# A change to a kernel

A Trainium2 kernel in raw Bass. Each change is traced through the code before it is run; then its result is given, and at the end why.

## The inputs

From the reference program:

~~~python
kernel_name = 'mk_gnn_preln_d1_gnn_r64_d209f4'
_drawn_inputs = setup_inputs
def setup_inputs(seed: int=0):
    np.random.seed(seed)
    _w = jnp.asarray
    def _rec_inputs():
        import jax
        import jax.numpy as jnp
        _gk = jax.random.key(seed)
        x = -0.0001126 + 1 * jax.random.normal(jax.random.fold_in(_gk, 1), (50000, 256), jnp.float32)
        src = jax.random.randint(jax.random.fold_in(_gk, 2), (12500,), 0, 50000, jnp.int32)
        dst = jax.random.randint(jax.random.fold_in(_gk, 3), (12500,), 0, 50000, jnp.int32)
        _o = jnp.argsort(dst, stable=True)
        src = src[_o]
        dst = dst[_o]
        edge_type_8 = jax.random.randint(jax.random.fold_in(_gk, 12), (12500,), 0, 8, jnp.int32)
        return (x, src, dst, edge_type_8)
    x, src, dst, edge_type_8 = _rec_inputs()
    def _L0_gnn_setup():
        import jax, jax.numpy as jnp
        import numpy as np
        N = 30000
        E = 9375
        FIN = 256
        FOUT = 256
        R = 8
        key = jax.random.key(seed)
        ks = jax.random.split(key, 6)
        x = jax.random.normal(ks[0], (N, FIN), dtype=jnp.float32)
        W = jax.random.normal(ks[1], (R, FIN, FOUT), dtype=jnp.float32) * (1.0 / np.sqrt(FIN))
        W_root = jax.random.normal(ks[2], (FIN, FOUT), dtype=jnp.float32) * (1.0 / np.sqrt(FIN))
        bias = jax.random.normal(ks[3], (FOUT,), dtype=jnp.float32) * 0.01
        edge_index = jax.random.randint(ks[4], (2, E), 0, N, dtype=jnp.int64)
        edge_type = jax.random.randint(ks[5], (E,), 0, R, dtype=jnp.int64)
        return {'x': x, 'W': W, 'W_root': W_root, 'bias': bias, 'edge_index': edge_index, 'edge_type': edge_type}
    _L0_gnn_all = _L0_gnn_setup()
    _L0_gnn_in = {k: v for k, v in _L0_gnn_all.items() if k in ('W', 'W_root', 'bias')}
    del _L0_gnn_all
    return {'x': x, 'src': src, 'dst': dst, 'edge_type_8': edge_type_8, 'L0_gnn_W': _L0_gnn_in['W'], 'L0_gnn_W_root': _L0_gnn_in['W_root'], 'L0_gnn_bias': _L0_gnn_in['bias']}
def setup_inputs(seed=0):
    import zlib
    import numpy as np
    out = dict(_drawn_inputs(seed))
    spreads = {}
    factors = {'L0_gnn_bias': 8.0}
    for name, (base, spread) in spreads.items():
        noise = np.random.default_rng([zlib.crc32(name.encode()), seed]).standard_normal(out[name].shape)
        drawn = base * np.exp(spread * noise) if base else spread * noise
        out[name] = jnp.asarray(drawn.astype(out[name].dtype))
    for name, factor in factors.items():
        out[name] = (out[name] * factor).astype(out[name].dtype)
    return out
~~~

## The kernel

This version passes the check below. Parts that the changes do not touch are left out, as marked.

~~~python
from contextlib import ExitStack
import concourse.bass as bass
from concourse import mybir
F32 = mybir.dt.float32
F32R = mybir.dt.float32r
BF16 = mybir.dt.bfloat16
I32 = mybir.dt.int32
ALU = mybir.AluOpType
ACT = mybir.ActivationFunctionType
AX_X = mybir.AxisListType.X
P = 128
UNROLL = 4
DENSE, PAIRS = 4, 2
SLOTS = 4
EDGE = 3
BIG = 1 << 20
EPS = 1e-05
SORT_BLOCKS = 9
SORT, LINK, MSG, BRIDGE, AGG, ROOT = range(6)
EDGES = (MSG, AGG)
SPLIT = {LINK: (0, 1), MSG: (0, 1), BRIDGE: (0, 1), AGG: (0, 1), ROOT: (0, 1)}
def cdiv(a, b):
    return -(-a // b)
def wait(eng, sem, value):
    if not isinstance(value, int) or value > 0:
        eng.wait_ge(sem, value)
class Plan:
    def __init__(self, n, f, e, r):
        self.N, self.F, self.E, self.R = n, f, e, r
        self.GROUP = P * DENSE
        self.STEPS = cdiv(n, self.GROUP)
        self.BLOCK = P - 1
        self.BLOCKS = cdiv(e, self.BLOCK)
        self.TILES = (e + r * (P - 1)) // P
        assert self.TILES % EDGE == 0 and self.BLOCKS % EDGE == 0 and self.BLOCKS % SORT_BLOCKS == 0
        lengths = [self.BLOCKS // SORT_BLOCKS, 4, self.TILES // EDGE, 1, self.BLOCKS // EDGE]
        lengths.append(self.STEPS - sum(lengths))
        assert min(lengths) > 0
        self.first = [sum(lengths[:k]) for k in range(len(lengths) + 1)]
        self.split0 = [sum(n * self.splits_in(k) for k, n in enumerate(lengths[:kind])) for kind in range(len(lengths))]
        self.job0 = [sum(n * self.jobs_in(k) for k, n in enumerate(lengths[:kind])) for kind in range(len(lengths))]
    def kind(self, s):
        return max(k for k in (SORT, LINK, MSG, BRIDGE, AGG, ROOT) if self.first[k] <= s)
    def jobs_in(self, kind):
        return EDGE + PAIRS if kind in EDGES else PAIRS
    def split(self, kind, pair):
        return pair is not None and kind in SPLIT and pair in SPLIT[kind]
    def splits_in(self, kind):
        return sum(self.split(kind, pair) for pair in range(PAIRS))
    def count(self, slot, kinds, before):
        return sum(1 for s in range(before) if s % UNROLL == slot and self.kind(s) in kinds)
class Step:
    def __init__(self, plan, base, turn=None):
        self.plan, self.base, self.turn = plan, base, turn
        self.slot = base % UNROLL
        self.kind = plan.kind(base)
        self.next_kind = plan.kind(base + 1)
    def lin(self, a, c):
        return a * self.base + c if self.turn is None else self.turn * (a * UNROLL) + (a * self.base + c)
    def nth(self, a=1, c=0):
        return self.lin(a, c - a * self.plan.first[self.kind])
    def use(self, scale, c, kinds=range(6)):
        n = self.plan.count(self.slot, kinds, self.base)
        return scale * n + c if self.turn is None else self.turn * scale + (scale * n + c)
    def jobs(self):
        order = [(0, None), (None, 0), (1, None), (None, 1), (None, 2)] if self.kind in EDGES else [(0, None), (1, None)]
        first = Step(self.plan, self.base)
        return [(pos, pair, edge, first.job(pos) % SLOTS) for pos, (pair, edge) in enumerate(order)]
    def job(self, pos, c=0):
        return self.nth(self.plan.jobs_in(self.kind), self.plan.job0[self.kind] + pos + c)
    def last_job(self, c=0):
        return self.job(self.plan.jobs_in(self.kind) - 1, c)
    def nth_split(self, pair, c=0):
        before = sum(self.plan.split(self.kind, q) for q in range(pair))
        return self.nth(self.plan.splits_in(self.kind), self.plan.split0[self.kind] + before + c)
    def back(self, pos, k):
        st = self
        while pos < k:
            if st.turn is None and st.base == 0:
                return None
            st, pos = st.after(-1), pos + len(st.after(-1).jobs())
        return st, pos - k
    def tiles(self):
        return DENSE + EDGE if self.kind in EDGES else DENSE
    def after(self, k):
        return Step(self.plan, self.base + k, self.turn)
def run_steps(eng, plan, body, ends=None):
    for a, b in zip(plan.first[:-1], plan.first[1:]):
        if b <= (ends or plan.STEPS):
            head = a + UNROLL + (b - a) % UNROLL
            turns = (b - UNROLL - head) // UNROLL
            if turns < 2:
                head, turns = b, 0
            for s in range(a, head):
                body(Step(plan, s))
            if turns:
                with eng.Fori(0, turns) as turn:
                    for c in range(UNROLL):
                        body(Step(plan, head + c, turn))
            for s in range(head + UNROLL * turns, b):
                body(Step(plan, s))
def build(nc, x, src, dst, etype, W, W_root, bias, out):
    N, F = x.shape
    R = W.shape[0]
    E = src.shape[0]
    KC = F // P
    pl = Plan(N, F, E, R)
    BLOCK, BLOCKS, TILES, STEPS = pl.BLOCK, pl.BLOCKS, pl.TILES, pl.STEPS
    MSG0, AGG0, ROOT0 = (pl.first[k] for k in (MSG, AGG, ROOT))
    SORT_RING = 2 * SORT_BLOCKS
    COLS = TILES + BLOCKS
    TEVEN = TILES + TILES % 2
    LASTROW = N - pl.GROUP
    PAD = N + 10000
    assert F == 2 * P and PAD + 1 < (1 << 16) and TILES <= P and BLOCKS <= P
    ctx = ExitStack()
    with ctx:
        def sb(name, shape, dt=F32):
            return ctx.enter_context(nc.sbuf_tensor(name, shape, dt))
        early = ExitStack()
        def pre(name, shape, dt=F32):
            return early.enter_context(nc.sbuf_tensor(name, shape, dt))
        def ps(name, shape, dt=F32):
            return ctx.enter_context(nc.psum_tensor(name, shape, dt))
        def sem(name):
            return ctx.enter_context(nc.semaphore(name))
        msgs = nc.dram_tensor("msgs", [TILES * P, F], F32, kind="Internal").ap()
# ... lines 128 to 141 left out
        wcol = sb("wcol", [P, TILES])
        tile_type_i = sb("tile_type_i", [1, TILES], I32)
        need_i = sb("need_i", [1, 2, BLOCKS], I32)
        xin = [sb(f"xin{u}", [P, DENSE, F]) for u in range(UNROLL)]
# ... lines 146 to 182 left out
        types_i = pre("types_i", [P, R], I32)
        types = pre("types", [P, R])
        total = pre("total", [P, 8, R])
        total_i = pre("total_i", [P, 2, R], I32)
# ... lines 187 to 212 left out
        psP = ps("psP", [P, 512])
# ... lines 214 to 225 left out
        s_gidx = sem("s_gidx")
        s_types = sem("s_types")
        s_need = sem("s_need")
        s_eps = sem("s_eps")
# ... lines 230 to 257 left out
        def node_rows(t, st):
            if st.turn is None:
                r0 = min(st.base * pl.GROUP, LASTROW)
                v = t[r0:r0 + pl.GROUP, :]
            else:
                v = t[bass.ds(st.lin(pl.GROUP, 0), pl.GROUP), :]
            return v.rearrange("(p j) f -> p (j f)", p=P)
        def flat(t):
            return t[:, :, :].rearrange("p a b -> p (a b)")
        @block.sync
        def _(sp):
            LAST = BLOCKS - 1
            TAIL = E - (BLOCK * LAST - 1)
            sp.wait_ge(s_fill, 3)
            n_list = 0
            for row, lst, width in ((rowd_i, dst, P + 1), (rows_i, src, P), (rowt_i, etype, P)):
                body = bass.AP(tensor=lst.tensor, offset=BLOCK - 1, ap=[[BLOCK, LAST - 1], [1, width]])
                sp.dma_start(row[1:LAST, 0:width], body).then_inc(s_list, 16)
                sp.dma_start(row[0:1, 1:width],
# ... lines 277 to 282 left out
            for u in range(UNROLL):
                sp.dma_start(flat(xin[u]), node_rows(x, Step(pl, u))).then_inc(x_in[u], 16)
            for k in range(KC):
                sp.dma_start(wr_sb[:, k, :], W_root[k * P:(k + 1) * P, :]).then_inc(s_w, 16)
                sp.dma_start(w_sb[:, k * R * F:(k + 1) * R * F].rearrange("p (r o) -> p r o", r=R),
                             W[:, k * P:(k + 1) * P, :].rearrange("r p o -> p r o")).then_inc(s_w, 16)
            def relay(st):
                sp.wait_ge(x_out[st.slot], st.use(16, 16))
                sp.sem_inc(rows_out, 1)
            def body(st):
                u = st.slot
                pos = 2 if st.kind in EDGES else 1
                sp.wait_ge(fin, st.job(pos, 1))
                last = st.turn is None and st.base == STEPS - 1
                if last:
                    relay(st.after(-1))
                sp.dma_start(node_rows(out, st), flat(xout[u % 2])).then_inc(x_out[u], 16)
                if st.turn is not None or st.base + UNROLL < STEPS:
                    sp.dma_start(flat(xin[u]), node_rows(x, st.after(UNROLL))).then_inc(x_in[u], 16)
                if st.kind == MSG:
                    sp.wait_ge(fin, st.job(4, 1))
                    sp.dma_start(msgs[bass.ds(st.nth(EDGE * P), EDGE * P), :].rearrange("(k p) f -> p k f", k=EDGE),
                                 mbuf[u][:, :, :]).then_inc(m_out[u], 16)
                if not last and not (st.turn is None and st.base == 0):
                    relay(st.after(-1))
            run_steps(sp, pl, body)
            relay(Step(pl, STEPS - 1))
        @block.gpsimd
        def _(pool):
# ... lines 312 to 332 left out
            def slot_indices(slot, cols):
                nc.gpsimd.tensor_copy(slot[:, :], cols).then_inc(idx_ready, 1)
            def gather_x(st):
                u = st.slot
                for k in range(EDGE):
                    nc.gpsimd.indirect_dma_start(
                        out=xg[u][:, k, :], out_offset=None, in_=x[:, :],
                        in_offset=bass.IndirectOffsetOnAxis(ap=gslot[u][:, k:k + 1], axis=0)).then_inc(g_in[u], 16)
            def gather_m(st):
                u = st.slot
                for k in range(EDGE):
                    nc.gpsimd.indirect_dma_start(
                        out=mbuf[u][:, k, :], out_offset=None, in_=msgs[:, :],
                        in_offset=bass.IndirectOffsetOnAxis(ap=mslot[u][:, k:k + 1], axis=0)).then_inc(m_in[u], 16)
            order = [("x", s) for s in range(MSG0, MSG0 + UNROLL)]
            for s in range(MSG0, ROOT0):
                if pl.kind(s + UNROLL) in EDGES:
                    order.append(("x", s + UNROLL))
                if s + 1 == pl.first[MSG + 1]:
                    order += [("m", t) for t in range(AGG0, AGG0 + UNROLL)]
                if s >= AGG0 and s + UNROLL < ROOT0:
                    order.append(("m", s + UNROLL))
            def copies(rows, st):
                n = order.index((rows, st.base)) + 1
                return n if st.turn is None else st.turn * (UNROLL * (2 if st.kind == AGG else 1)) + n
            def edge_cols(st):
                return bass.ds(st.nth(EDGE, 0 if st.kind == MSG else TILES), EDGE)
            def fetch_x(st):
                slot_indices(gslot[st.slot], gidx[:, edge_cols(st)])
                if st.kind == AGG:
                    nc.gpsimd.tensor_copy(eslot[st.slot][:, :], cole[:, bass.ds(st.nth(EDGE), EDGE)]).then_inc(e_slot, 1)
                pool.wait_ge(idx_ready, copies("x", st))
                pool.sem_inc(fetches, 1)
                gather_x(st)
            def fetch_m(st):
                slot_indices(mslot[st.slot], midx[:, bass.ds(st.nth(EDGE), EDGE)])
                pool.wait_ge(idx_ready, copies("m", st))
                pool.sem_inc(fetches, 1)
                gather_m(st)
            pool.wait_ge(s_gidx, 1)
            for s in range(MSG0, MSG0 + UNROLL):
                fetch_x(Step(pl, s))
            def body(st):
                nxt = st.after(UNROLL)
                if st.kind < MSG:
                    return
                if nxt.kind in EDGES:
                    pool.wait_ge(fin, st.last_job(1))
                    fetch_x(nxt)
                if st.turn is None and st.base + 1 == pl.first[MSG + 1]:
                    for u in range(UNROLL):
                        pool.wait_ge(m_out[u], 16 * pl.count(u, (MSG,), STEPS))
                    for s in range(AGG0, AGG0 + UNROLL):
                        fetch_m(Step(pl, s))
                if st.kind == AGG and nxt.kind == AGG:
                    fetch_m(nxt)
            run_steps(pool, pl, body, ends=ROOT0)
            pool.wait_ge(s_need, 1)
            for b in range(BLOCKS):
                if b % EDGE == 0:
                    pool.wait_ge(fin, Step(pl, AGG0 + b // EDGE).last_job(1))
                steps_needed = nc.gpsimd.value_load(need_i[0:1, 1, b:b + 1], min_val=1, max_val=STEPS)
                pool.wait_ge(rows_out, steps_needed)
                pool.sem_inc(fetches, 1)
                nc.gpsimd.indirect_dma_start(
                    out=out[:, :], out_offset=bass.IndirectOffsetOnAxis(ap=oidx[:, b:b + 1], axis=0),
                    in_=orow[:, b, :], in_offset=None, bounds_check=N - 1, oob_is_err=False).then_inc(s_scat, 16)
            pool.wait_ge(s_scat, 16 * BLOCKS)
        @block.scalar
        def _(act):
            act.wait_ge(s_eps, 1)
            def deviations(st):
                n = st.tiles()
                act.wait_ge(stats, st.lin(1, 1))
                nc.scalar.activation(std[:, 0:n], mv[:, 0:n, 1], ACT.Sqrt, bias=eps[:, 0:1]).then_inc(std_ready, 1)
            def norm(st, j):
                pos, pair, edge, v = j
                u = st.slot
                if pos == 0:
                    act.wait_ge(ln_ready, st.lin(1, 1))
                wait(act, turned, st.job(pos, 1 - SLOTS))
                if pair is None:
                    t = DENSE + edge
                    ins = nc.scalar.activation(h[v][:, 0, :], xg[u][:, edge, :], ACT.Relu,
                                               scale=rstd[u][:, t:t + 1], bias=nmean[u][:, t:t + 1])
                else:
                    for c in range(2):
                        t = 2 * pair + c
                        ins = nc.scalar.activation(h[v][:, c, :], xin[u][:, t, :], ACT.Relu,
                                                   scale=rstd[u][:, t:t + 1], bias=nmean[u][:, t:t + 1])
                ins.then_inc(normed, 1)
            def evacuate(st, j):
                pos, pair, edge, v = j
                act.wait_ge(turned, st.job(pos, 1))
                wait(act, prods, st.job(pos, 1 - SLOTS))
                n = KC if pair is None else 2 * KC
                into = hT_a if pl.split(st.kind, pair) else hT
                nc.scalar.activation(into[v][:, 0:n, :], psT[v % 2][:, 0:n, :], ACT.Copy).then_inc(hT_ready, 1)
            def body(st):
                jobs, left = st.jobs(), STEPS if st.turn is not None else STEPS - st.base
                for i, j in enumerate(jobs):
                    evacuate(st, j)
                    if i + 2 < len(jobs):
                        norm(st, jobs[i + 2])
                    elif left > 1:
                        nxt = st.after(1)
                        norm(nxt, nxt.jobs()[i + 2 - len(jobs)])
                if left > 2:
                    deviations(st.after(2))
            act.wait_ge(s_w, 16 * 2 * KC)
            nc.scalar.activation(wr_a[:, :, :], wr_sb[:, :, :], ACT.Copy).then_inc(wa_ready, 1)
            for s in range(2):
                deviations(Step(pl, s))
                if s == 0:
                    for j in Step(pl, 0).jobs()[:2]:
                        norm(Step(pl, 0), j)
            run_steps(act, pl, body)
        @block.vector
        def _(dve):
            chain = [0]
            def link(ins):
                chain[0] += 1
                ins.then_inc(s_c, 1)
                dve.wait_ge(s_c, chain[0])
            V = nc.vector
            pe_done = [0]
            def from_pe():
                pe_done[0] += 1
                dve.wait_ge(s_pp, pe_done[0])
            def to_pe(ins):
                ins.then_inc(s_pv, 1)
            def bn(st, tiles):
                u = st.slot
                for t in tiles:
                    if t == 0:
                        dve.wait_ge(x_in[u], st.use(16, 16))
                    if t == DENSE:
                        dve.wait_ge(g_in[u], st.use(16 * EDGE, 16 * EDGE, EDGES))
                    tile = xin[u][:, t, :] if t < DENSE else xg[u][:, t - DENSE, :]
                    ins = V.bn_stats(raw[:, t, :], tile)
                return ins
            def aggregate(st):
                n = st.tiles()
                for t in range(n):
                    ins = V.bn_aggr(mv[:, t, :], raw[:, t, :])
                ins.then_inc(stats, 1)
            def scales(st):
                u, n = st.slot, st.tiles()
                dve.wait_ge(std_ready, st.lin(1, 1))
                V.reciprocal(rstd[u][:, 0:n], std[:, 0:n]).then_inc(inv_ready, 1)
                dve.wait_ge(inv_ready, st.lin(1, 1))
                ins = V.scalar_tensor_tensor(out=nmean[u][:, 0:n], in0=mv[:, 0:n, 0], scalar=-1.0,
                                             in1=rstd[u][:, 0:n], op0=ALU.mult, op1=ALU.mult)
                if st.kind == AGG:
                    ins.then_inc(nm_ready, 1)
                    dve.wait_ge(nm_ready, st.nth(1, 1))
                    V.memset(rstd[u][0:1, DENSE:DENSE + EDGE], 0.0)
                    ins = V.memset(nmean[u][0:1, DENSE:DENSE + EDGE], 0.0)
                ins.then_inc(ln_ready, 1)
            def statistics(s):
                bn(Step(pl, s), range(DENSE)).then_inc(bn_raw, 1)
                dve.wait_ge(bn_raw, s + 1)
                aggregate(Step(pl, s))
            dve.wait_ge(s_pool, 9)
            link(V.tensor_copy(iota_f[:, :], iota_i[:, :]))
            link(V.tensor_copy(types[:, :], types_i[:, :]))
            dve.wait_ge(s_list, 16 * 9)
            link(V.tensor_copy(rowd[:, :], rowd_i[:, :]))
# ... lines 501 to 507 left out
            link(V.memset(rowo[:, 0:1], float(BIG)))
            link(V.tensor_scalar(rowg[:, :], rowd[:, 0:P], float(N - 1), None, ALU.min))
            link(V.scalar_tensor_tensor(out=rowk[:, :], in0=rowt[:, :], scalar=65536.0, in1=rowd[:, 0:P],
                                        op0=ALU.mult, op1=ALU.add))
            link(V.tensor_scalar(rowk[:, :], rowk[:, :], 1.0, None, ALU.add))
            tb = rowt[:, 1:P].rearrange("b (a j) -> b a j", a=1).broadcast_to([BLOCKS, R, BLOCK])
            yb = types[0:BLOCKS, :].rearrange("b (r a) -> b r a", a=1).broadcast_to([BLOCKS, R, BLOCK])
            link(V.tensor_tensor(onehot[:, :, :], tb, yb, ALU.is_equal))
            link(V.tensor_tensor_scan(flat(rank), flat(notfirst), flat(onehot), 0.0, ALU.mult, ALU.add))
# ... lines 517 to 535 left out
            statistics(0)
            scales(Step(pl, 0))
            from_pe()
            link(V.tensor_scalar(total[:, 1, :], psP[:, 16:16 + R], float(P - 1), None, ALU.add))
# ... lines 540 to 567 left out
            def one_hot_tiles(b):
                wait(dve, s_perm, b - SORT_RING + 1)
                for c, val in enumerate((cols_, colk)):
                    ins = V.tensor_scalar(tiles2[:, b % SORT_RING, c, :], iota_f[:, 0:TEVEN], colq[:, b:b + 1],
                                          val[:, b:b + 1], ALU.is_equal, ALU.mult)
                ins.then_inc(s_tile, 1)
            def take_keys():
                dve.wait_ge(s_perm, BLOCKS)
                V.tensor_copy(gidx[:, 0:TILES], psR[:, 0:TILES]).then_inc(s_gidx, 1)
                to_pe(V.tensor_copy(keyc[:, :], psR[:, TEVEN:TEVEN + TILES]))
                qb = iota_f[0:1, 0:TILES].rearrange("a (r q) -> a r q", r=1).broadcast_to([1, R - 1, TILES])
                eb = total[0:1, 3, 0:R - 1].rearrange("a (r q) -> a r q", q=1).broadcast_to([1, R - 1, TILES])
                link(V.tensor_tensor(begun[:, :, :], qb, eb, ALU.is_ge))
                link(V.tensor_reduce(tile_type[:, :], begun[:, :, :].rearrange("a r q -> a q r"), AX_X, ALU.add))
                V.tensor_copy(tile_type_i[:, :], tile_type[:, :]).then_inc(s_types, 1)
            def run_lengths():
                from_pe()
                link(V.tensor_copy(keyr[:, :], psP[0:TILES, 0:P]))
                link(V.memset(same[:, :], 0.0))
                link(V.tensor_tensor(same[:, 1:P], keyr[:, 1:P], keyr[:, 0:P - 1], ALU.is_equal))
                link(V.tensor_tensor_scan(runf[:, :], same[:, 0:P], ones[0:TILES, :], 0.0, ALU.mult, ALU.add))
                link(V.tensor_scalar(gate[:, :], same[:, 1:P + 1], -1.0, 1.0, ALU.mult, ALU.add))
                link(V.tensor_tensor(gate[:, :], gate[:, :], runf[:, :], ALU.mult))
                link(V.tensor_tensor_scan(runt[:, ::-1], same[:, P:0:-1], gate[:, ::-1], 0.0, ALU.mult, ALU.add))
                to_pe(V.tensor_copy(same[:, 0:1], same[:, 0:1]))
            def join_runs():
# ... lines 594 to 596 left out
                T = TILES
# ... lines 598 to 612 left out
            def run_weights():
                from_pe()
                link(V.tensor_copy(carryc[:, :], psP[0:TILES, 0:2]))
                for key_col, c in ((0, 0), (P - 1, 1)):
                    link(V.tensor_scalar(gate[:, :], keyr[:, :], keyr[:, key_col:key_col + 1], carryc[:, c:c + 1],
                                         ALU.is_equal, ALU.mult))
                    link(V.tensor_tensor(runt[:, :], runt[:, :], gate[:, :], ALU.add))
                link(V.tensor_scalar(runt[:, :], runt[:, :], 1.0, None, ALU.max))
                to_pe(V.reciprocal(runf[:, :], runt[:, :]))
            def take_weights():
                from_pe()
                link(V.tensor_copy(wcol[:, :], psP[:, 0:TILES]))
            def steps_needed():
                from_pe()
                link(V.tensor_copy(need[:, 0, :], psP[0:1, 0:BLOCKS]))
                link(V.tensor_copy(need_i[:, 0, :], need[:, 0, :]))
                link(V.tensor_scalar(need_i[:, 1, :], need_i[:, 0, :], 9, None, ALU.arith_shift_right))
                link(V.tensor_scalar(need[:, 0, :], need[:, 0, :], float(LASTROW), None, ALU.is_ge))
                link(V.tensor_copy(need[:, 1, :], need_i[:, 1, :]))
                link(V.tensor_tensor(need[:, 1, :], need[:, 1, :], need[:, 0, :], ALU.add))
                link(V.tensor_scalar(need[:, 1, :], need[:, 1, :], 1.0, float(STEPS), ALU.add, ALU.min))
                V.tensor_copy(need_i[:, 1, :], need[:, 1, :]).then_inc(s_need, 1)
            links = (take_keys, run_lengths, join_runs, run_weights)
            def select(st):
                u = st.slot
                dve.wait_ge(spread, st.nth(1, 1))
                d = cold[:, bass.ds(st.nth(EDGE), EDGE)].rearrange("p (k a) -> p k a", a=1).broadcast_to([P, EDGE, P])
                V.tensor_tensor(smat[u % 2][:, :, :], psR[:, 0:EDGE * P].rearrange("p (k e) -> p k e", k=EDGE), d,
                                ALU.is_equal).then_inc(s_ready, 1)
            def split(st, j):
                pos, pair, edge, v = j
                if pl.split(st.kind, pair):
                    dve.wait_ge(hT_ready, st.job(pos, 1))
                    wait(dve, prods, st.job(pos, 1 - SLOTS))
                    V.tensor_tensor(hT_b[v % 2][:, :, :], psT[v % 2][:, :, :], hT_a[v][:, :, :].bitcast(F32),
                                    ALU.subtract).then_inc(hb_ready, 1)
            def finish(st, j):
                nxt, p = (st, j[0] + 1) if j[0] + 1 < len(st.jobs()) else (st.after(1), 0)
                if not (st.turn is None and st.base == STEPS - 1 and p == 0):
                    split(nxt, nxt.jobs()[p])
                pos, pair, edge, v = j
                u = st.slot
                dve.wait_ge(prods, st.job(pos, 1))
                if pair is not None:
                    if pair == 0:
                        if not (st.turn is None and st.base < 2):
                            old = st.after(-2)
                            dve.wait_ge(x_out[old.slot], old.use(16, 16))
                    V.scalar_tensor_tensor(out=xout[u % 2][:, 2 * pair:2 * pair + 2, :], in0=psO[v][:, :, :],
                                           scalar=0.0, in1=xin[u][:, 2 * pair:2 * pair + 2, :],
                                           op0=ALU.max, op1=ALU.add).then_inc(fin, 1)
                elif st.kind == MSG:
                    if edge == 0:
                        wait(dve, m_out[u], st.use(16, 0, (MSG,)))
                    V.tensor_scalar(mbuf[u][:, edge, :], psO[v][:, 0, :],
                                    wcol[:, bass.ds(st.nth(EDGE, edge), 1)], None, ALU.mult).then_inc(fin, 1)
                else:
                    nxt = st if edge + 1 < EDGE else st.after(1)
                    k = (edge + 1) % EDGE
                    if not (st.turn is None and st.base == ROOT0 - 1 and edge == EDGE - 1):
                        if k == 0:
                            dve.wait_ge(m_in[nxt.slot], nxt.use(16 * EDGE, 16 * EDGE, (AGG,)))
                        V.tensor_copy(mbuf[nxt.slot][0:1, k, :], psO[v][0:1, 0, :]).then_inc(carry, 1)
                    V.scalar_tensor_tensor(out=orow[:, bass.ds(st.nth(EDGE, edge), 1), :]
                                           .rearrange("p a f -> p (a f)"), in0=psO[v][:, 0, :],
                                           scalar=0.0, in1=xg[u][:, edge, :],
                                           op0=ALU.max, op1=ALU.add).then_inc(fin, 1)
            def body(st):
                jobs, left = st.jobs(), STEPS if st.turn is not None else STEPS - st.base
                nxt, far = st.after(1), st.after(2)
                if st.turn is None and st.base == AGG0:
                    dve.wait_ge(m_in[st.slot], 16 * EDGE)
                    V.memset(mbuf[st.slot][0:1, 0, :], 0.0).then_inc(carry, 1)
                if left > 1:
                    scales(nxt)
                more = range(DENSE, far.tiles()) if left > 2 else ()
                if st.kind not in EDGES:
                    sort = (range((st.base + 1) * SORT_BLOCKS, min((st.base + 2) * SORT_BLOCKS, BLOCKS))
                            if st.kind == SORT else ())
                    for b in sort[:SORT_BLOCKS // 2]:
                        one_hot_tiles(b)
                    if left > 2:
                        ins = bn(far, range(0, DENSE))
                        if more:
                            ins = bn(far, more)
                        ins.then_inc(bn_raw, 1)
                        dve.wait_ge(bn_raw, far.lin(1, 1))
                    finish(st, jobs[0])
                    if left > 2:
                        aggregate(far)
                    if st.kind == LINK:
                        links[st.nth()]()
                    for b in sort[SORT_BLOCKS // 2:]:
                        one_hot_tiles(b)
                    finish(st, jobs[1])
                    if nxt.kind == AGG:
                        select(nxt)
                    if st.kind == BRIDGE and st.nth() == 0:
                        steps_needed()
                    return
                finish(st, jobs[0])
                if st.turn is None and st.base == MSG0:
                    take_weights()
                ins = bn(far, range(0, DENSE))
                finish(st, jobs[1])
                if nxt.kind == AGG:
                    select(nxt)
                if more:
                    ins = bn(far, more)
                ins.then_inc(bn_raw, 1)
                dve.wait_ge(bn_raw, far.lin(1, 1))
                finish(st, jobs[2])
                aggregate(far)
                finish(st, jobs[3])
                finish(st, jobs[4])
            for b in range(SORT_BLOCKS):
                one_hot_tiles(b)
            statistics(1)
            dve.wait_ge(wa_ready, 1)
            V.tensor_tensor(wr_b[:, :, :], wr_sb[:, :, :], wr_a[:, :, :].bitcast(F32), ALU.subtract).then_inc(wb_ready, 1)
            run_steps(dve, pl, body)
        @block.tensor
        def _(pe):
            MM = nc.tensor.matmul
            ready = [0]
            def from_dve():
                ready[0] += 1
                pe.wait_ge(s_pv, ready[0])
            pe.wait_ge(s_pool, 9)
            from_dve()
            rowtot = total[0:BLOCKS, 0, :]
            MM(psP[0:BLOCKS, 0:R], upper[0:BLOCKS, 0:BLOCKS], rowtot, start=True, stop=True)
            MM(psP[:, 16:16 + R], ones[0:BLOCKS, :], rowtot, start=True, stop=True).then_inc(s_pp, 1)
            from_dve()
            for i, row in enumerate((rowd, rowe, rows, rowk, rowpf[:, 0, :], rowpf[:, 1, :], rowg, rowp, rowo)):
                if i >= 2:
                    from_dve()
                nc.tensor.transpose(turned_rows[i % 2][:, 0:BLOCKS], row[:, 0:P], ident[0:BLOCKS, 0:BLOCKS]).then_inc(s_pp, 1)
            from_dve()
            from_dve()
            def permute(b):
                pe.wait_ge(s_lane, b + 1)
                pe.wait_ge(s_tile, b + 1)
                MM(psR[:, 0:2 * TEVEN], lanes[:, b % SORT_RING, :],
                   tiles2[:, b % SORT_RING, :, :].rearrange("p a q -> p (a q)"),
                   start=(b == 0), stop=(b == BLOCKS - 1)).then_inc(s_perm, 1)
            def turn_keys():
                from_dve()
                nc.tensor.transpose(psP[0:TILES, 0:P], keyc[:, :], ident[:, :]).then_inc(s_pp, 1)
            def turn_ends():
                from_dve()
                for c, col in enumerate((keyr[:, 0:1], keyr[:, P - 1:P], runf[:, P - 1:P], runt[:, 0:1])):
                    ins = nc.tensor.transpose(psR[0:1, c * TILES:(c + 1) * TILES], col, ident[0:TILES, 0:TILES])
                ins.then_inc(s_pp, 1)
            def turn_carries():
                from_dve()
                for c in range(2):
                    ins = MM(psP[0:TILES, c:c + 1], link_row[:, 4 + c, 0:TILES], ones[0:1, 0:1], start=True, stop=True)
                ins.then_inc(s_pp, 1)
            def turn_weights():
                from_dve()
                nc.tensor.transpose(psP[:, 0:TILES], runf[:, :], ident[0:TILES, 0:TILES]).then_inc(s_pp, 1)
            def turn_last_dst():
                nc.tensor.transpose(psP[0:1, 0:BLOCKS], rowd[:, P - 1:P],
                                    ident[0:BLOCKS, 0:BLOCKS]).then_inc(s_pp, 1)
            links = (turn_keys, turn_ends, turn_carries, turn_weights)
            pe.wait_ge(s_w, 16 * 2 * KC)
            def turn(st, j):
                pos, pair, edge, v = j
                pe.wait_ge(normed, st.job(pos, 1))
                wait(pe, hT_ready, st.job(pos, 1 - 2))
                before = st.back(pos, 2)
                if before:
                    step, p = before
                    pair_before = step.jobs()[p][1]
                    if pl.split(step.kind, pair_before):
                        pe.wait_ge(hb_ready, step.nth_split(pair_before, 1))
                for t in range(1 if pair is None else 2):
                    for k in range(KC):
                        ins = nc.tensor.transpose(psT[v % 2][:, t * KC + k, :], h[v][:, t, k * P:(k + 1) * P], ident[:, :])
                ins.then_inc(turned, 1)
            def spread_dst(st):
                if not (st.turn is None and st.base == AGG0):
                    pe.wait_ge(s_ready, st.nth())
                pe.wait_ge(e_slot, st.nth(1, 1))
                for k in range(EDGE):
                    e = eslot[st.slot][:, k:k + 1]
                    ins = nc.tensor.transpose(psR[:, k * P:(k + 1) * P], e.broadcast_to([P, P]), ident[:, :])
                ins.then_inc(spread, 1)
            def product(st, j):
                pos, pair, edge, v = j
                if pair is None and st.kind == MSG:
                    if st.turn is None and st.base == MSG0 and edge == 0:
                        pe.wait_ge(s_types, 1)
                    r = nc.tensor.value_load(tile_type_i[0:1, bass.ds(st.nth(EDGE, edge), 1)], min_val=0, max_val=R - 1)
                pe.wait_ge(hT_ready, st.job(pos, 1))
                wait(pe, fin, st.job(pos, 1 - SLOTS))
                if pair is not None:
                    MM(psO[v][:, :, :].rearrange("p a f -> p (a f)"), ones3[:, :],
                       bias_rows[:, :, :].rearrange("p a f -> p (a f)"), start=True, stop=False, skip_group_check=True)
                    if pl.split(st.kind, pair):
                        if st.turn is None and pos == 0 and st.base == pl.first[LINK]:
                            pe.wait_ge(wb_ready, 1)
                        terms = ((hT_a, wr_a), (hT_a, wr_b), (hT_b, wr_a))
                    else:
                        terms = ((hT, wr_sb),)
                    for i, (left, right) in enumerate(terms):
                        if i == 2:
                            pe.wait_ge(hb_ready, st.nth_split(pair, 1))
                        for t in range(2):
                            for k in range(KC):
                                ins = MM(psO[v][:, t, :], left[v % len(left)][:, t * KC + k, :], right[:, k, :], start=False,
                                         stop=(i == len(terms) - 1 and t == 1 and k == KC - 1), skip_group_check=True)
                elif st.kind == MSG:
                    for k in range(KC):
                        ins = MM(psO[v][:, 0, :], hT[v][:, k, :], w_sb[:, bass.ds(r * F + k * R * F, F)],
                                 start=(k == 0), stop=(k == KC - 1))
                else:
                    u = st.slot
                    MM(psO[v][:, 0, :], ones3_agg[:, :], bias_rows[:, 0, :], start=True, stop=False)
                    for k in range(KC):
                        MM(psO[v][:, 0, :], hT[v][:, k, :], wr_sb[:, k, :], start=False, stop=False)
                    if edge == 0:
                        pe.wait_ge(s_ready, st.nth(1, 1))
                        pe.wait_ge(m_in[u], st.use(16 * EDGE, 16 * EDGE, (AGG,)))
                    pe.wait_ge(carry, st.nth(EDGE, edge + 1))
                    ins = MM(psO[v][:, 0, :], smat[u % 2][:, edge, :], mbuf[u][:, edge, :], start=False, stop=True)
                ins.then_inc(prods, 1)
            def body(st):
                jobs = st.jobs()
                turn(st, jobs[0])
                if not (st.turn is None and st.base == 0):
                    prev = st.after(-1)
                    product(prev, prev.jobs()[-1])
                if st.kind == SORT:
                    sort = range(st.base * SORT_BLOCKS, (st.base + 1) * SORT_BLOCKS)
                    for b in sort[:SORT_BLOCKS // 2]:
                        permute(b)
                for a, b in zip(jobs[1:], jobs[:-1]):
                    turn(st, a)
                    product(st, b)
                    if st.turn is None and b[0] == 0 and pl.first[LINK] < st.base <= MSG0:
                        links[st.base - pl.first[LINK] - 1]()
                    if st.kind == BRIDGE and st.nth() == 0:
                        turn_last_dst()
                    if a[0] == min(2, len(jobs) - 1) and st.next_kind == AGG:
                        spread_dst(st.after(1))
                if st.kind == SORT:
                    for b in sort[SORT_BLOCKS // 2:]:
                        permute(b)
            run_steps(pe, pl, body)
            last = Step(pl, STEPS - 1)
            product(last, last.jobs()[-1])
_INS = ["x", "src", "dst", "edge_type_8", "L0_gnn_W", "L0_gnn_W_root", "L0_gnn_bias"]
def kernel(**inputs):
    import numpy as _np
    import concourse.bacc as _bacc
    from concourse import mybir as _mybir
    from concourse.bass_utils import run_bass_kernel_spmd as _run
    nc = _bacc.Bacc("TRN2", target_bir_lowering=False, num_devices=1)
    arrays, args = {}, []
    for name in _INS:
        a = _np.ascontiguousarray(inputs[name])
        arrays[f"in_{name}_dram"] = a
        args.append(nc.dram_tensor(f"in_{name}_dram", a.shape, _mybir.dt.from_np(a.dtype), kind="ExternalInput").ap())
    out = nc.dram_tensor("out_dram", inputs["x"].shape, _mybir.dt.float32, kind="ExternalOutput").ap()
    build(nc, *args, out)
    r = _run(nc, [arrays], core_ids=[0])
    return r.results[0]["out_dram"]
~~~

## The check

Each version is built for the chip and then run in the instruction-level simulator with its race detector on. The run must end, and the outputs must be finite and agree with the reference within bounds. A version can fail by a data race, a semaphore race, a deadlock, NaN or inf, wrong values, a read of memory that it has not written, or a refusal by the build. The simulator fills memory that was never written with NaN and refuses most reads of bytes that still belong to an earlier tile.

## Change 1, to the kernel above

~~~diff
--- before.py
+++ after.py
@@ -33,7 +33,7 @@
         self.BLOCKS = cdiv(e, self.BLOCK)
         self.TILES = (e + r * (P - 1)) // P
         assert self.TILES % EDGE == 0 and self.BLOCKS % EDGE == 0 and self.BLOCKS % SORT_BLOCKS == 0
-        lengths = [self.BLOCKS // SORT_BLOCKS, 4, self.TILES // EDGE, 1, self.BLOCKS // EDGE]
+        lengths = [self.BLOCKS // SORT_BLOCKS, 3, self.TILES // EDGE, 1, self.BLOCKS // EDGE]
         lengths.append(self.STEPS - sum(lengths))
         assert min(lengths) > 0
         self.first = [sum(lengths[:k]) for k in range(len(lengths) + 1)]
@@ -646,10 +646,11 @@
                     wait(dve, prods, st.job(pos, 1 - SLOTS))
                     V.tensor_tensor(hT_b[v % 2][:, :, :], psT[v % 2][:, :, :], hT_a[v][:, :, :].bitcast(F32),
                                     ALU.subtract).then_inc(hb_ready, 1)
-            def finish(st, j):
+            def split_after(st, j):
                 nxt, p = (st, j[0] + 1) if j[0] + 1 < len(st.jobs()) else (st.after(1), 0)
                 if not (st.turn is None and st.base == STEPS - 1 and p == 0):
                     split(nxt, nxt.jobs()[p])
+            def finish(st, j):
                 pos, pair, edge, v = j
                 u = st.slot
                 dve.wait_ge(prods, st.job(pos, 1))
@@ -683,8 +684,6 @@
                 if st.turn is None and st.base == AGG0:
                     dve.wait_ge(m_in[st.slot], 16 * EDGE)
                     V.memset(mbuf[st.slot][0:1, 0, :], 0.0).then_inc(carry, 1)
-                if left > 1:
-                    scales(nxt)
                 more = range(DENSE, far.tiles()) if left > 2 else ()
                 if st.kind not in EDGES:
                     sort = (range((st.base + 1) * SORT_BLOCKS, min((st.base + 2) * SORT_BLOCKS, BLOCKS))
@@ -697,23 +696,29 @@
                             ins = bn(far, more)
                         ins.then_inc(bn_raw, 1)
                         dve.wait_ge(bn_raw, far.lin(1, 1))
-                    finish(st, jobs[0])
+                    split_after(st, jobs[0])
                     if left > 2:
                         aggregate(far)
+                    finish(st, jobs[0])
                     if st.kind == LINK:
                         links[st.nth()]()
                     for b in sort[SORT_BLOCKS // 2:]:
                         one_hot_tiles(b)
+                    if left > 2:
+                        scales(far)
+                    split_after(st, jobs[1])
                     finish(st, jobs[1])
                     if nxt.kind == AGG:
                         select(nxt)
                     if st.kind == BRIDGE and st.nth() == 0:
                         steps_needed()
                     return
+                split_after(st, jobs[0])
                 finish(st, jobs[0])
                 if st.turn is None and st.base == MSG0:
                     take_weights()
                 ins = bn(far, range(0, DENSE))
+                split_after(st, jobs[1])
                 finish(st, jobs[1])
                 if nxt.kind == AGG:
                     select(nxt)
@@ -721,13 +726,18 @@
                     ins = bn(far, more)
                 ins.then_inc(bn_raw, 1)
                 dve.wait_ge(bn_raw, far.lin(1, 1))
+                split_after(st, jobs[2])
                 finish(st, jobs[2])
                 aggregate(far)
+                split_after(st, jobs[3])
                 finish(st, jobs[3])
+                scales(far)
+                split_after(st, jobs[4])
                 finish(st, jobs[4])
             for b in range(SORT_BLOCKS):
                 one_hot_tiles(b)
             statistics(1)
+            scales(Step(pl, 1))
             dve.wait_ge(wa_ready, 1)
             V.tensor_tensor(wr_b[:, :, :], wr_sb[:, :, :], wr_a[:, :, :].bitcast(F32), ALU.subtract).then_inc(wb_ready, 1)
             run_steps(dve, pl, body)
~~~

### Trace

1. Hunks in order.
 - `lengths`: LINK goes from 4 steps to 3; every `pl.first` after it, `split0`, `job0` and the ROOT length move.
 - `finish` is cut: its first part becomes `split_after` (touches psT, hT_a, hT_b, hb_ready); the rest keeps fin, xout, mbuf, orow.
 - `scales(nxt)` is removed from the head of the vector body.
 - Dense steps: `split_after`, `aggregate(far)`, `finish`, then `scales(far)` before the last `split_after`/`finish`.
 - Edge steps: `split_after` before each `finish`; `scales(far)` after job 3's `finish`.
 - Prologue: `scales(Step(pl, 1))` after `statistics(1)`. It touches std, mv, rstd, nmean, std_ready, inv_ready, ln_ready.

2. Plan numbers. N=50000 gives STEPS = cdiv(50000, 512) = 98. E=12500 gives BLOCKS = cdiv(12500, 127) = 99 and TILES = (12500 + 8*127)//128 = 105. Lengths were 11, 4, 35, 1, 33, 14; now they are 11, 3, 35, 1, 33, 15. So `first` = 0, 11, 14, 49, 50, 83, 98. All lengths are positive and the divisibility assert holds.

3. Does `scales(Step(pl, 1))` in the prologue wait for something that waits for it? It needs std_ready >= 2. The scalar queue runs `deviations` of step 0, two `norm` calls of step 0 (ln_ready >= 1, given by `scales(Step(pl, 0))`), then `deviations` of step 1 on stats >= 2, given by `statistics(1)`. Its s_w wait comes earlier and needs only loads. Closed: ln_ready reaches 2 before the loop.

4. Dense step, say st=12: `scales(far)` needs std_ready >= 15, hence `deviations(14)` at the end of scalar body(12). Before it stand `evacuate(12,0)`, `norm(13,0)`, `evacuate(12,1)`, `norm(13,1)`. The norms need ln_ready >= 14, set by `scales(13)` during step 11. The evacuations need turned, and the tensor queue issues `turn(12,1)` before `product(12,0)`; it depends on hb_ready of step 11's job 1, split during step 11. stats >= 15 comes from `aggregate(far)`, earlier on the vector queue. Nothing needs `finish(12, jobs[1])`, so there is no cycle.

5. Edge step, say st=14: `scales(16)` precedes `split_after(jobs[4])` and `finish(jobs[4])`. `deviations(16)` follows `evacuate(14,4)`, which needs `turn(14,4)` and prods of job 0. The tensor queue does `product(14,2)` before that turn; its hb_ready comes from `split_after(14, jobs[1])`, already issued. `norm(15,0)` and `norm(15,1)` need ln_ready >= 16, set during step 13. No cycle. At the AGG end (82), far is 84 and exists.

6. Could mv or std be overwritten early, having one buffer each? `aggregate(far)` of the next step follows `scales(far)` on the vector queue, behind the `bn_raw` wait on a vector instruction issued after `scales(far)`; `deviations` of the following step waits for that aggregate's stats. RAW from the vector to itself goes through stats then std_ready, plus inv_ready for rstd. rstd has four slots by step: slot (st+2)%4 last served st-2, whose norms precede the deviation waited upon. nm_ready uses `st.nth(1, 1)` and each AGG step calls `scales` once. Closed.

7. Now LINK with 3 steps. The vector side still has `links = (take_keys, run_lengths, join_runs, run_weights)` and `links[st.nth()]()`. LINK steps are 11, 12, 13, so indices 0, 1, 2: `take_keys`, `run_lengths`, `join_runs`. Index 3, `run_weights`, is never called. Is another caller printed? None.

8. The tensor side: `pl.first[LINK] < st.base <= MSG0` means 11 < base <= 14, with index base - 12: 0, 1, 2, that is `turn_keys`, `turn_ends`, `turn_carries`. `turn_weights` is never called either. Before, base 15 gave index 3.

9. Do the counts then hang? Missing pairs match: `run_weights` loses one `from_pe` and one `to_pe`, `turn_weights` loses one `from_dve` and one s_pp increment. `join_runs` is partly left out; it is unchanged, and the pairing around it in the four-link version loses the same amount on both sides. So `take_weights` at step MSG0 = 14 is now satisfied by `turn_carries` instead of `turn_weights`, and `steps_needed` by `turn_last_dst`. No deadlock; the wait is met by the wrong product.

10. What does `take_weights` read? `link(V.tensor_copy(wcol[:, :], psP[:, 0:TILES]))` reads 128 partitions by 105 columns. `turn_weights`, which alone prints a write of that whole rectangle, is gone. What remains: `turn_keys` wrote `psP[0:TILES, 0:P]`, partitions 0..104, keys up to several hundred thousand; `turn_carries` wrote columns 0..1 of partitions 0..104. The startup matmuls wrote columns 0..7 of partitions 0..98 and columns 16..23 of all partitions. So wcol holds keys and carries instead of reciprocals of run lengths.

11. Are partitions 105..127 written? `turned_rows` is assigned in left-out lines, so it may or may not include psP. If it does, those transposes cover only columns 0:BLOCKS = 0..98. Columns 99..104 on partitions 105..127 have no printed writer in either case. The simulator leaves NaN there, so `wcol` receives NaN in at least a 23 by 6 corner. Bits do not matter here: it is data that no matmul wrote.

12. Where does the NaN go? `V.tensor_scalar(mbuf[u][:, edge, :], psO[v][:, 0, :], wcol[:, bass.ds(...)], None, ALU.mult)` multiplies messages of tiles 99..104, steps 47 and 48, by it. They are stored to `msgs`, gathered by `fetch_m`, and summed by `smat`, where a NaN row spreads even through zero weights. If psP is not among `turned_rows`, nearly every tile has NaN from step 14 on.

13. Ordering of the misread: `take_weights` waits on s_pp of `turn_carries`, issued at base 14 after `product(14,0)`, before `take_weights` on fin-free terms. `turn_last_dst` comes 35 steps later behind fin waits. No race on psP shows.

14. Forecast. The statistics reordering holds. The shorter LINK drops the fourth link on both engines, so the weights are never computed, on every schedule. NaN from the unwritten part of psP is met first, at `wcol`; wrong finite weights in the remaining rows are the second fault. The same event could be reported as a read of unwritten memory, but NaN on the way is the likelier report.

Verdict before the run: it produces NaN or inf (chance of passing: 3 in 100).

### Result

The version read memory that it had not written, or went out of bounds.

~~~text
RuntimeError: Attempt to read data for psum tensor psP (id: 8) accessed memory that's partially uninitialized
~~~

## Trying a fix

Steps 7, 8 and 10 found it: the message's `psP` is the tensor `take_weights` copies as `psP[:, 0:TILES]`, whose sole full printed writer, `turn_weights`, is never called with three LINK steps. A repair must run `run_weights` and `turn_weights` before that copy while keeping LINK short.

~~~diff
--- before.py
+++ after.py
@@ -717,4 +717,5 @@
                 finish(st, jobs[0])
                 if st.turn is None and st.base == MSG0:
+                    run_weights()
                     take_weights()
                 ins = bn(far, range(0, DENSE))
@@ -864,4 +865,6 @@
                     if st.turn is None and b[0] == 0 and pl.first[LINK] < st.base <= MSG0:
                         links[st.base - pl.first[LINK] - 1]()
+                        if st.base == MSG0:
+                            turn_weights()
                     if st.kind == BRIDGE and st.nth() == 0:
                         turn_last_dst()
~~~

At base 14 the tensor queue issues `turn_carries`, then `turn_weights`; the vector queue runs `run_weights`, then `take_weights`, after `finish` of job 0, so `from_pe` and `from_dve` pair again. `run_weights` needs only the carries already issued, so no cycle forms, and `wcol` is filled before edge 0 uses it. The risk is a left-out line that counts on four LINK steps, or memory of the `pre` tensors reused in step 14. Chance of passing: 87 in 100.

The patched version passed the check.

The run confirms that the patched version passes with LINK at 3 steps; it was not run on a chip. The patch cures the fault: the weights are computed before `take_weights` copies them. It gives up an overlap: at base 14 the tensor queue waits in `turn_weights` for the vector queue's `run_weights` before it goes on to job 2's turn. The fourth entry of both `links` tuples is now unused and could be dropped.

## Why change 1 failed

The check refuses a read of PSUM that is partly unwritten, and the order of the semaphores does not make up for a missing write. That four links are needed comes from the code's four-entry `links` on both engines. Before the change, LINK's four steps ran all four vector entries, and the tensor queue ran its four at bases 12 to 15, so the whole rectangle was written before it was copied.

A chip would be harmed (not run): by the code, partitions 0 to 104 of `wcol` would hold keys and carries instead of weights, and the rest whatever `psP` held there.

The trace in hindsight. The fault was located correctly, but the predicted report was not the one that came: the check refused the read itself. Steps 7 to 10, and step 11 as to the part of `psP` that has no printed writer, decided it.

Step 14 is false in "NaN from the unwritten part of psP is met first" and "NaN on the way is the likelier report". The read was refused first, a possibility that step 14 itself named as the alternative. Step 11's "so `wcol` receives NaN" is false for the same reason: the copy was refused. The NaN path of step 12 was therefore not reached.

Step 11 left `turned_rows` open, and step 9 rested partly on the left-out part of `join_runs`. The result is consistent with step 9's claim that no deadlock comes first; it does not settle `turned_rows`.

The second fault that step 14 named, wrong finite weights, is absent from the patched version, where `run_weights` and `turn_weights` run again. Its pass also bears out the reordered statistics of steps 3 to 6 with LINK at 3 steps.

To carry over. When a phase length is changed, count the entries of every list indexed by the step within that phase, on each engine. Where producer and consumer both lose an entry, counted semaphores can still match, so check which write now satisfies the next wait.
